# A change to a kernel

A Trainium2 kernel in raw Bass for eight cores. Each change is traced through the code before it is run; then its result is given, and at the end why.

## The inputs

From the reference program:

~~~python
kernel_name = 'mk_seq_preln_d1_jaxref_2048_50e964'
def setup_inputs(seed: int = 0):
    np.random.seed(seed)
    _w = jnp.asarray
    def _L0_attn_setup():
        import jax, jax.numpy as jnp
        import numpy as np
        EPS = 1e-06
        def rms_norm(x, weight):
            xf = x.astype(jnp.float32)
            normed = xf * jax.lax.rsqrt(jnp.mean(xf * xf, axis=-1, keepdims=True) + EPS)
            return normed.astype(x.dtype) * weight
        B, S, E = (2, 4096, 2048)
        H, D, M = (16, 128, 1024)
        key = jax.random.key(seed)
        ks = jax.random.split(key, 8)
        std = 0.02
        return {'query_input': jax.random.normal(ks[0], (B, S, E), dtype=jnp.float32), 'W_in': jax.random.normal(ks[1], (H * D, E), dtype=jnp.float32) * std, 'W_q': jax.random.normal(ks[2], (D, D), dtype=jnp.float32) * std, 'W_k': jax.random.normal(ks[3], (D, D), dtype=jnp.float32) * std, 'W_v': jax.random.normal(ks[4], (D, D), dtype=jnp.float32) * std, 'stored_patterns': jax.random.normal(ks[5], (H, M, D), dtype=jnp.float32) * std, 'norm_query_w': jnp.ones((E,), dtype=jnp.float32), 'norm_retrieved_w': jnp.ones((H * D,), dtype=jnp.float32), 'beta': jnp.asarray(1.0, dtype=jnp.float32)}
    _L0_attn_in = _L0_attn_setup()
    def _L0_ffn_setup():
        import jax, jax.numpy as jnp
        import numpy as np
        HIDDEN = 2048
        INTER = 8192
        B, S = (4, 1024)
        def _qmatmul(x, w_int8, scale):
            y = jnp.einsum('bsh,ho->bso', x, w_int8.astype(x.dtype))
            return y * scale
        key = jax.random.key(seed)
        ks = jax.random.split(key, 7)
        x = jax.random.normal(ks[0], (B, S, HIDDEN), dtype=jnp.float32)
        w_gate = jax.random.randint(ks[1], (HIDDEN, INTER), -128, 128, dtype=jnp.int32).astype(jnp.int8)
        w_up = jax.random.randint(ks[2], (HIDDEN, INTER), -128, 128, dtype=jnp.int32).astype(jnp.int8)
        w_down = jax.random.randint(ks[3], (INTER, HIDDEN), -128, 128, dtype=jnp.int32).astype(jnp.int8)
        s_gate = jax.random.uniform(ks[4], (INTER,), dtype=jnp.float32) * 0.02 + 0.001
        s_up = jax.random.uniform(ks[5], (INTER,), dtype=jnp.float32) * 0.02 + 0.001
        s_down = jax.random.uniform(ks[6], (HIDDEN,), dtype=jnp.float32) * 0.02 + 0.001
        return {'x': x, 'w_gate': w_gate, 'w_up': w_up, 'w_down': w_down, 's_gate': s_gate, 's_up': s_up, 's_down': s_down}
    _L0_ffn_in = _L0_ffn_setup()
    _d = {
        "L0_attn_query_input": _L0_attn_in["query_input"],
        "L0_attn_W_in": _L0_attn_in["W_in"],
        "L0_attn_W_q": _L0_attn_in["W_q"],
        "L0_attn_W_k": _L0_attn_in["W_k"],
        "L0_attn_W_v": _L0_attn_in["W_v"],
        "L0_attn_stored_patterns": _L0_attn_in["stored_patterns"],
        "L0_attn_norm_query_w": _L0_attn_in["norm_query_w"],
        "L0_attn_norm_retrieved_w": _L0_attn_in["norm_retrieved_w"],
        "L0_attn_beta": _L0_attn_in["beta"],
        "L0_ffn_w_gate": _L0_ffn_in["w_gate"],
        "L0_ffn_w_up": _L0_ffn_in["w_up"],
        "L0_ffn_w_down": _L0_ffn_in["w_down"],
        "L0_ffn_s_gate": _L0_ffn_in["s_gate"],
        "L0_ffn_s_up": _L0_ffn_in["s_up"],
        "L0_ffn_s_down": _L0_ffn_in["s_down"],
    }
    _x0 = _d["L0_attn_query_input"]
    _d["L0_attn_query_input"] = jax.random.normal(jax.random.fold_in(jax.random.key(seed), 1), (2, 4096, 2048), dtype=_x0.dtype)
    del _x0
    return _d
~~~

## The kernel

This version passes the check below. Parts that the changes do not touch are left out, as marked.

~~~python
import numpy as np
from contextlib import ExitStack
import concourse.bass as bass
import concourse.mybir as mybir
from concourse.bass_utils import run_bass_kernel_spmd
F32 = mybir.dt.float32
BF16 = mybir.dt.bfloat16
I8 = mybir.dt.int8
I32 = mybir.dt.int32
U8 = mybir.dt.uint8
AF = mybir.ActivationFunctionType
ALU = mybir.AluOpType
NCORE = 8
T = 1024
NT = 8
HT = 512
E = 2048
EC = 16
H = 16
D = 128
M = 1024
MC = 8
II = 8192
IC = 64
NQ = 4
EPS_LN = 1e-5
EPS_RMS = 1e-6
O_KT = 0
O_V = 32768
VW = 130
O_ET = 66048
O_PJ = 82432
O_A = 84480
O_NS = 117248
O_PAT = 125440
O_FUSE = 0
O_SG = 131072
O_NQT = 133632
O_X = 166400
O_T3 = 182784
O_WR = 184832
O_W = 193024
ARENA = 209408
A_ONLY = 10
N_HALF = 14
class Lane:
    def __init__(self, sem):
        self.sem = sem
        self.n = 0
        self.ops = []
        self.seen = {}
    def wait(self, *toks):
        for tok in toks:
            if tok is None:
                continue
            sem, val = tok
            if self.seen.get(id(sem), 0) >= val:
                continue
            self.seen[id(sem)] = val
            self.ops.append(lambda En, s=sem, v=val: En.wait_ge(s, v))
    def do(self, fn, *toks):
        self.wait(*toks)
        self.ops.append(fn)
    def tick(self, fn, *toks):
        self.wait(*toks)
        self.n += 1
        self.ops.append(lambda En, fn=fn, s=self.sem: fn(En).then_inc(s, 1))
        return (self.sem, self.n)
class Slot:
    def __init__(self, sem):
        self.sem = sem
        self.n = 0
    def dma(self, lane, dst, src, *toks):
        lane.wait(*toks)
        self.n += 16
        lane.ops.append(lambda En, d=dst, s=src, h=self.sem: En.dma_start(out=d, in_=s).then_inc(h, 16))
        return (self.sem, self.n)
def _build_nc():
    nc = bass.Bass("TRN2", target_bir_lowering=False)
    def din(name, shape, dt):
        return nc.dram_tensor(name, shape, dt, kind="ExternalInput").ap()
    x_d = din("x", [NT, 128, E], F32)
# ... lines 83 to 91 left out
    out_d = nc.dram_tensor("out", [NT, 128, E], F32, kind="ExternalOutput").ap()
    x1sp_d = nc.dram_tensor("x1sp", [NT, 128, E], F32, kind="ExternalOutput").ap()
    ctx = ExitStack()
    with ctx:
        def sb(name, cols, dt):
            return ctx.enter_context(nc.sbuf_tensor(name, [128, cols], dt))
        AR = sb("arena", ARENA, U8)
        ARb = AR.bitcast(BF16)
        ARf = AR.bitcast(F32)
        mats = sb("mats_s", 512, BF16)
        wk, wq, wvT, ident = [mats[:, i * 128:(i + 1) * 128] for i in range(4)]
        gm = sb("gm_s", 128, BF16)
        cols = sb("cols_s", 1 + EC + 2 * IC, F32)
        beta = cols[:, 0:1]
        nqw = cols[:, 1:1 + EC]
        sgc = cols[:, 1 + EC:1 + EC + IC]
        suc = cols[:, 1 + EC + IC:1 + EC + 2 * IC]
        bsig = sb("bsig_s", 1, F32)
        rs = sb("rs_s", 16, F32)
        bns = sb("bns_s", 4 * 24, F32)
        mv1 = sb("mv1_s", NT * 2, F32)
        u1 = sb("u1_s", NT * 2, F32)
        r1 = sb("r1_s", NT * 2, F32)
        c1 = sb("c1_s", NT * 4, F32)
        ic2 = sb("ic2_s", NT, F32)
        e2 = sb("e2_s", NT, F32)
        ssm = sb("ssm_s", NT, F32)
        rq = sb("rq_s", NT, F32)
        mv2 = sb("mv2_s", NT * 2, F32)
        r2 = sb("r2_s", NT, F32)
        n2 = sb("n2_s", NT, F32)
        nwa = sb("nwa_s", 8, F32)
        nwb = sb("nwb_s", 8, F32)
        npa = sb("npa_s", 8, F32)
        npb = sb("npb_s", 8, F32)
        def bv(off, n):
            return ARb[:, off // 2: off // 2 + n]
        def fv(off, n):
            return ARf[:, off // 4: off // 4 + n]
        PS = ctx.enter_context(nc.psum_tensor("PS", [128, 4096], F32))
        PSb = PS.bitcast(BF16)
        def sem(name):
            return ctx.enter_context(nc.semaphore(name))
# ... lines 135 to 138 left out
        sp = Lane(sem("sp"))
        s_cols = Slot(sem("dcols"))
        s_mats = Slot(sem("dmats"))
        s_x = [Slot(sem("dx%d" % i)) for i in range(4)]
# ... lines 143 to 145 left out
        s_spill = [Slot(sem("dsp%d" % i)) for i in range(NT)]
# ... lines 147 to 150 left out
        s_out = [Slot(sem("dout%d" % i)) for i in range(4)]
        def bank(b, n=512, at=0):
            return PS[:, b * 512 + at: b * 512 + at + n]
        bank_free = [[] for _ in range(8)]
        xb = [fv(O_X, 2048), fv(O_X + 8192, 2048), fv(O_A + 16384, 2048), fv(O_A + 24576, 2048)]
        xg = [fv(O_X, 2048), fv(O_X + 8192, 2048), fv(O_PAT, 2048)]
        ns = [bv(O_NS, 2048), bv(O_NS + 4096, 2048)]
        wb = [bv(O_W + i * 4096, 2048) for i in range(4)]
        patb = [bv(O_PAT + i * 2048, 1024) for i in range(2)]
        kT = bv(O_KT, 16384)
        v3 = bv(O_V, H * MC * VW).rearrange("p (g c) -> p g c", c=VW)
        eT = [bv(O_ET + i * 8192, 4096) for i in range(2)]
        pj = [bv(O_PJ + i * 1024, 512) for i in range(2)]
        A = bv(O_A, NT * E)
        A3 = A.rearrange("p (j c) -> p j c", c=E)
        nqT = [bv(O_NQT + hf * 16384, 8192).rearrange("p (ec t) -> p ec t", t=HT) for hf in range(2)]
        x1T = nqT
        ssq = fv(O_T3, NT * H)
        ssq3 = ssq.rearrange("p (j h) -> p j h", h=H)
        junk = bv(O_T3 + 512, 128)
        wr = fv(O_WR, 2048)
        t_x = [None] * NT
        t_cols = s_cols.dma(act, cols[:], cols_d)
        t_mats = s_mats.dma(pool, mats[:], mats_d)
        for j in range(4):
            t_x[j] = s_x[j].dma(sp, xb[j], x_d[j])
        t_bsig = act.tick(lambda En: En.activation(bsig[:], beta, AF.Sigmoid), t_cols)
        t_ones = dve.tick(lambda En: En.memset(v3[:, :, D:VW], 1.0))
        slots = [(0, h) for h in range(A_ONLY)]
        for h in range(A_ONLY, H):
            slots += [(0, h), (1, h)]
        slots += [(1, h) for h in list(range(8, A_ONLY)) + list(range(8))]
        NS = len(slots)
        w_heads = []
        w_index = []
        for hf, h in slots:
            if not w_heads or w_heads[-1] != h:
                w_heads.append(h)
            w_index.append(len(w_heads) - 1)
        e_heads = []
        for hf, h in slots:
            if h not in e_heads:
                e_heads.append(h)
        t_w = {}
        w_done = {}
        t_pat = {}
        pat_done = {}
        def load_w(n):
            if n < len(w_heads) and n not in t_w:
                t_w[n] = s_w[n % 4].dma(pool, wb[n % 4], win_d[w_heads[n]], w_done.get(n - 4))
        def load_pat(n):
            if n < H and n not in t_pat:
                t_pat[n] = s_pat[n % 2].dma(pool, patb[n % 2], patT_d[e_heads[n]], pat_done.get(n - 2))
        t_wr = s_wr.dma(sp, wr, wr_d)
        pool.wait(t_x[0])
        load_pat(0)
        load_w(0)
        pool.wait(t_x[3])
        load_pat(1)
        load_w(1)
        def newton(dst, src, n, tok, eng):
            def op(f, e=eng):
                def run():
                    tok[0] = e.tick(f, tok[0])
                return run
            ops = [op(lambda En: En.tensor_scalar(dst.bitcast(I32), src.bitcast(I32), -0.5, 1597463007.0,
                                                  ALU.mult, ALU.add), dve)]
            if eng is dve:
                ya, yb = nwa[:, 0:n], nwb[:, 0:n]
                for _ in range(3):
                    ops += [op(lambda En: En.tensor_tensor(ya, dst, dst, ALU.mult)),
                            op(lambda En: En.scalar_tensor_tensor(yb, ya, -0.5, src, ALU.mult, ALU.mult)),
                            op(lambda En: En.scalar_tensor_tensor(dst, yb, 1.5, dst, ALU.add, ALU.mult))]
            else:
                ya, yb = npa[:, 0:n], npb[:, 0:n]
                for _ in range(3):
                    ops += [op(lambda En: En.tensor_tensor(ya, dst, dst, ALU.mult)),
                            op(lambda En: En.tensor_tensor(yb, ya, src, ALU.mult)),
                            op(lambda En: En.tensor_scalar(ya, yb, -0.5, 1.5, ALU.mult, ALU.add)),
                            op(lambda En: En.tensor_tensor(dst, ya, dst, ALU.mult))]
            return ops
        def run_all(fs):
            for f in fs:
                f()
        def moments(xt, k, mv, i0, i1, *toks):
            st = bns[:, k * 24:(k + 1) * 24]
            dve.wait(*toks)
            for i in range(i0, i1):
                t = dve.tick(lambda En, i=i: En.bn_stats(st[:, i * 6:(i + 1) * 6],
                                                         xt[:, i * 512:(i + 1) * 512]))
            if i1 == 4:
                t = dve.tick(lambda En: En.bn_aggr(mv, st), t)
            return t
        t_c1 = [None] * NT
        t_nqs = [None] * NT
        nsfree = [None, None]
        t_nqT = [[], []]
        def ln_in(j, i0=0, i1=4):
            u, mv = u1[:, 2 * j:2 * j + 2], mv1[:, 2 * j:2 * j + 2]
            t = moments(xb[j % 4], j % 4, mv, i0, i1, t_x[j])
            if i1 < 4:
                return None
            dve.do(lambda En: En.tensor_scalar(u[:, 0:1], mv[:, 1:2], EPS_LN, None, ALU.add), t)
            return dve.tick(lambda En: En.tensor_scalar(u[:, 1:2], mv[:, 1:2], 1.0 + EPS_RMS,
                                                        EPS_RMS * EPS_LN, ALU.mult, ALU.add), t)
        def ln_cols(j, t):
            mv, r, c = mv1[:, 2 * j:2 * j + 2], r1[:, 2 * j:2 * j + 2], c1[:, 4 * j:4 * j + 4]
            t_nb = dve.tick(lambda En: En.tensor_scalar(c[:, 0:1], mv[:, 0:1], r[:, 1:2], -1.0,
                                                        ALU.mult, ALU.mult), t)
            dve.do(lambda En: En.tensor_scalar(c[:, 1:2], mv[:, 0:1], r[:, 0:1], -1.0, ALU.mult, ALU.mult))
            t_c1[j] = dve.tick(lambda En: En.tensor_scalar(c[:, 2:3], r[:, 0:1], 1.0, None, ALU.add))
            return t_nb
        def ln_more(j, n):
            t = dve.tick(lambda En: En.reciprocal(ic2[:, j:j + n], c13[:, j:j + n, 2]), *t_c1[j:j + n])
            t_ic2[j // 4] = dve.tick(lambda En: En.scalar_tensor_tensor(e2[:, j:j + n], ic2[:, j:j + n], EPS_LN,
                                                                  ic2[:, j:j + n], ALU.mult, ALU.mult), t)
        t_ic2 = [None, None]
        c13 = c1[:].rearrange("p (j c) -> p j c", c=4)
        def ln_apply(j, t_nb):
            r, c = r1[:, 2 * j:2 * j + 2], c1[:, 4 * j:4 * j + 4]
            if j >= 4:
                t_nqs[j] = pool.tick(lambda En: En.tensor_scalar(ns[j % 2], xb[j % 4], r[:, 1:2], c[:, 0:1],
                                                                 ALU.mult, ALU.add), t_nb, t_x[j], nsfree[j % 2])
                return
            t_nqs[j] = act.tick(lambda En: En.activation(ns[j % 2], xb[j % 4], AF.Identity, bias=c[:, 0:1],
                                                         scale=r[:, 1:2]), t_nb, t_x[j], nsfree[j % 2])
        def transposed(b, src, k0, n, *toks):
            pb = PSb[:, b * 1024: b * 1024 + n * 128]
            pe.wait(*bank_free[b], *toks)
            for i in range(n):
                f = lambda En, i=i: En.transpose(pb[:, i * 128:(i + 1) * 128],
                                                 src[:, (k0 + i) * 128:(k0 + i + 1) * 128], ident)
                if i < n - 1:
                    pe.do(f)
                else:
                    t = pe.tick(f)
            return pb.rearrange("p (k t) -> p k t", t=128), t
        def nqT_part(j, k0, n, b, eng=dve):
            pb, t = transposed(b, ns[j % 2], k0, n, t_nqs[j], t_mats)
            if k0 + n == EC:
                nsfree[j % 2] = t
            hf, o = j // 4, (j % 4) * 128
            if eng is dve:
                w3 = nqw[:, k0:k0 + n].unsqueeze(2).to_broadcast([128, n, 128])
                t = dve.tick(lambda En: En.tensor_tensor(nqT[hf][:, k0:k0 + n, o:o + 128], pb, w3, ALU.mult),
                             t, t_cols)
            else:
                act.wait(t)
                for i in range(n):
                    t = act.tick(lambda En, i=i: En.activation(nqT[hf][:, k0 + i, o:o + 128], pb[:, i, :], AF.Identity,
                                                               scale=nqw[:, k0 + i:k0 + i + 1]))
            bank_free[b] = [t]
            t_nqT[hf].append(t)
        def first_rows():
            t_s = [None] * 4
            for j in range(4):
                u, r = u1[:, 2 * j:2 * j + 2], r1[:, 2 * j:2 * j + 2]
                t = ln_in(j)
                t = dve.tick(lambda En, u=u: En.reciprocal(u, u), t)
                t_s[j] = act.tick(lambda En, u=u, r=r: En.sqrt(r, u), t)
                if j >= 1:
                    nqT_part(j - 1, 0, 8, 2 * ((j - 1) % 2))
                t_nb = ln_cols(j, t_s[j])
                ln_apply(j, t_nb)
                if j >= 1:
                    nqT_part(j - 1, 8, 8, 2 * ((j - 1) % 2) + 1, act)
                if j == 1:
                    t = pe.tick(lambda En: En.matmul(bank(7, 128), wk, wq, start=True, stop=True), t_mats)
                    tg[0] = dve.tick(lambda En: En.tensor_scalar(gm[:], bank(7, 128), bsig[:, 0:1], None, ALU.mult),
                                     t, t_bsig)
                    bank_free[7] = [tg[0]]
                if j == 2:
                    kv(0, 0, act, 4)
                    kv(0, 1, act, 5)
            nqT_part(3, 0, 8, 2)
            nqT_part(3, 8, 8, 3, act)
            kv(0, 2, dve, 6)
            kv(0, 3, dve, 7)
        def second_rows():
            jobs = {(1, 1): [lambda: ln_more(0, 4)]}
            def at(s, p, f):
                jobs.setdefault((s, p), []).append(f)
            tk = {}
            def nw(jj, part):
                if part == 0:
                    d, u = r1[:, 2 * jj:2 * jj + 4], u1[:, 2 * jj:2 * jj + 4]
                    tk[jj] = [tk[jj + 1]]
                    run_all(newton(d, u, 4, tk[jj], pool))
                else:
                    t = tk[jj][0]
                    for j in (jj, jj + 1):
                        tk[j] = ln_cols(j, t)
                    if jj == 6:
                        ln_more(4, 4)
            def stats(j, i0, i1):
                tk[j] = ln_in(j, i0, i1)
            for j, s, p in ((4, 2, 0), (5, 2, 2), (6, 4, 0), (7, 5, 0)):
                at(s, p, lambda j=j: stats(j, 0, 2))
                at(s, p + 1, lambda j=j: stats(j, 2, 4))
            for jj, s in ((4, 3), (6, 6)):
                at(s, 0, lambda jj=jj: nw(jj, 0))
                at(s, 2, lambda jj=jj: nw(jj, 1))
            for j, s, p in ((4, 3, 2), (5, 3, 3), (6, 6, 3), (7, 7, 1)):
                at(s, p, lambda j=j: ln_apply(j, tk[j]))
            for j, k0, s, p in ((4, 0, 4, 2), (4, 8, 4, 3), (5, 0, 5, 2), (5, 8, 6, 2),
                                (6, 0, 7, 2), (6, 8, 8, 2), (7, 0, 8, 3), (7, 8, 9, 2)):
                at(s, p, lambda j=j, k0=k0: nqT_part(j, k0, 8, 6))
            return jobs
        t_kT = {}
        tg = [None]
        t_v = {}
        def kv(n, c, eng, b=7):
            h = e_heads[n]
            pat = patb[n % 2]
            pe.wait(t_pat[n], tg[0], *bank_free[b])
            if c < 2:
                t = pe.tick(lambda En: En.matmul(bank(b), gm[:], pat[:, c * 512:(c + 1) * 512],
                                                 start=True, stop=True))
                dst = kT[:, h * M + c * 512: h * M + (c + 1) * 512]
                src = bank(b)
            else:
                for i in range(4):
                    mc = (c - 2) * 4 + i
                    f = lambda En, i=i, mc=mc: En.matmul(bank(b, 128, i * 128), pat[:, mc * 128:(mc + 1) * 128],
                                                         wvT, start=True, stop=True)
                    if i < 3:
                        pe.do(f)
                    else:
                        t = pe.tick(f)
                g = h * MC + (c - 2) * 4
                dst = v3[:, g:g + 4, 0:D]
                src = bank(b).rearrange("p (g d) -> p g d", d=D)
            if c == 3:
                pat_done[n] = t
                load_pat(n + 2)
                if n == 0:
                    load_w(2)
                    load_w(3)
            if eng is act:
                t = act.tick(lambda En: En.activation(dst, src, AF.Copy), t)
            else:
                t = dve.tick(lambda En: En.tensor_copy(dst, src), t)
            bank_free[b] = [t]
            (t_kT if c < 2 else t_v).setdefault(h, []).append(t)
        t_pj = {}
        def proj(s, k0, k1):
            hf, h = slots[s]
            n = w_index[s]
            if k0 == 0:
                pe.wait(t_w[n], *t_nqT[hf], *bank_free[6])
            w = wb[n % 4]
            for ec in range(k0, k1):
                f = lambda En, ec=ec: En.matmul(bank(6), w[:, ec * 128:(ec + 1) * 128], nqT[hf][:, ec, :],
                                                start=(ec == 0), stop=(ec == EC - 1))
                if ec < EC - 1:
                    pe.do(f)
            if k1 == EC:
                t = pe.tick(f)
                if s + 1 == NS or w_index[s + 1] != n:
                    w_done[n] = t
                    load_w(n + 4)
                t_pj[s] = dve.tick(lambda En: En.tensor_copy(pj[s % 2], bank(6)), t)
                bank_free[6] = [t_pj[s]]
        t_exp = {}
        def scores(s, p):
            hf, h = slots[s]
            b = 2 * (p % 2)
            pe.wait(t_pj[s], t_kT[h][p // 2], *bank_free[b], *bank_free[b + 1])
            for i in range(2):
                mc = 2 * p + i
                f = lambda En, i=i, mc=mc: En.matmul(bank(b + i), kT[:, h * M + mc * 128: h * M + (mc + 1) * 128],
                                                     pj[s % 2], start=True, stop=True)
                if i == 0:
                    pe.do(f)
                else:
                    t = pe.tick(f)
            t = act.tick(lambda En: En.activation(eT[s % 2][:, p * 1024:(p + 1) * 1024], bank(b, 1024), AF.Exp), t)
            bank_free[b] = [t]
            bank_free[b + 1] = [t]
            t_exp[s] = t
        t_A = [None, None]
        t_sq = [None, None]
        t_junk = [None]
        def values(s, j):
            hf, h = slots[s]
            b = 4 + j // 2
            o = (j % 2) * 132
            if j % 2 == 0:
                pe.wait(*bank_free[b])
            pe.wait(t_exp[s], *t_v[h], t_ones)
            for mc in range(MC):
                f = lambda En, mc=mc: En.matmul(bank(b, 129, o),
                                                eT[s % 2][:, mc * 512 + j * 128: mc * 512 + (j + 1) * 128],
                                                v3[:, h * MC + mc, 0:129], start=(mc == 0), stop=(mc == MC - 1))
                if mc < MC - 1:
                    pe.do(f)
                else:
                    t = pe.tick(f)
            if j % 2 == 1:
                u3 = bank(b, 264).rearrange("p (j c) -> p j c", c=132)
                j0 = hf * 4 + j - 1
                i0 = 4 * (s % 4) + j - 1
                r = rs[:, i0:i0 + 2]
                t = dve.tick(lambda En: En.reciprocal(r, u3[:, :, 128]), t)
                hs = slice(h * 128, (h + 1) * 128)
                dve.wait(t, t_wr, *(t_nqs if hf else t_nqs[:4]))
                for i in range(2):
                    ta = dve.tick(lambda En, i=i: En.scalar_tensor_tensor(
                        A3[:, j0 + i, hs], u3[:, i, 0:128], r[:, i:i + 1], wr[:, hs], ALU.mult, ALU.mult))
                t_A[hf] = ta
                for i in range(2):
                    t = act.tick(lambda En, i=i: En.activation(junk, u3[:, i, 0:128], AF.Square, scale=r[:, i:i + 1],
                                                               accum_out=ssq3[:, j0 + i, h:h + 1]), ta, t_junk[0])
                    t_junk[0] = t
                bank_free[b] = [t]
                t_sq[hf] = t
        t_spill = [None] * NT
        t_x1T = [[], []]
        t_x1n = [None] * NT
        def load_x(j, *toks):
            t_x[j] = s_xg[j % 3].dma(sp, xg[j % 3], x_d[j], *toks)
        def x1T_part(hf, j, k0, b):
            pb, t = transposed(b, ns[j % 2], k0, 8, t_x1n[j])
            if k0 == 8:
                nsfree[j % 2] = t
            o = (j % 4) * 128
            t = dve.tick(lambda En: En.tensor_copy(x1T[hf][:, k0:k0 + 8, o:o + 128], pb), t)
            bank_free[b] = [t]
            t_x1T[hf].append(t)
        def rows_g(hf, banks, eng):
            j0 = hf * 4
            js = [j0 + i for i in range(4)]
            plan = []
            tok = {}
            def at(pos, *fs):
                plan.extend((pos, f) for f in fs)
            q, m = rq[:, j0:j0 + 4], ssm[:, j0:j0 + 4]
            s3 = ssq3[:, j0:j0 + 4, :]
            t_rq = [None]
            def mean():
                t = t_sq[hf]
                for n in (8, 4, 2):
                    t = dve.tick(lambda En, n=n: En.tensor_tensor(s3[:, :, 0:n], s3[:, :, 0:n], s3[:, :, n:2 * n],
                                                                  ALU.add), t)
                t = dve.tick(lambda En: En.tensor_tensor(m, s3[:, :, 0], s3[:, :, 1], ALU.add), t)
                t_rq[0] = dve.tick(lambda En: En.tensor_scalar(m, m, 1.0 / E, EPS_RMS, ALU.mult, ALU.add), t)
            def ratio():
                t_rq[0] = dve.tick(lambda En: En.tensor_tensor(q, q, ic2[:, j0:j0 + 4], ALU.mult), t_rq[0], t_ic2[hf])
            at(0, mean, *newton(q, m, 4, t_rq, eng))
            at(3, ratio)
            def summed(j, hh):
                x = xg[j % 3]
                cs = slice(hh * 1024, (hh + 1) * 1024)
                tok[(j, hh)] = dve.tick(lambda En: En.scalar_tensor_tensor(
                    x[:, cs], A3[:, j, cs], rq[:, j:j + 1], x[:, cs], ALU.mult, ALU.add), t_x[j], t_rq[0])
                if hh == 1:
                    t_spill[j] = s_spill[j].dma(sp, x1sp_d[j], x, tok[(j, 1)])
            def stats(j, hh):
                x, st, mv = xg[j % 3], bns[:, (j % 4) * 24:(j % 4) * 24 + 24], mv2[:, 2 * j:2 * j + 2]
                u = u1[:, 2 * j:2 * j + 1]
                dve.wait(tok[(j, hh)])
                for i in (2 * hh, 2 * hh + 1):
                    t = dve.tick(lambda En, i=i: En.bn_stats(st[:, i * 6:(i + 1) * 6], x[:, i * 512:(i + 1) * 512]))
                if hh == 1:
                    t = dve.tick(lambda En: En.bn_aggr(mv, st), t)
                    tok[j] = [dve.tick(lambda En: En.tensor_scalar(u, mv[:, 1:2], e2[:, j:j + 1], None, ALU.add), t)]
            def root(j):
                run_all(newton(r2[:, j:j + 1], u1[:, 2 * j:2 * j + 1], 1, tok[j], eng))
            def shift(j):
                mv = mv2[:, 2 * j:2 * j + 2]
                tok[j][0] = dve.tick(lambda En: En.scalar_tensor_tensor(
                    n2[:, j:j + 1], mv[:, 0:1], -1.0, r2[:, j:j + 1], ALU.mult, ALU.mult), tok[j][0])
            def x1n(j):
                t_x1n[j] = act.tick(lambda En: En.activation(ns[j % 2], xg[j % 3], AF.Identity,
                                                             bias=n2[:, j:j + 1], scale=r2[:, j:j + 1]),
                                    tok[j][0], nsfree[j % 2])
                if j + 3 < NT:
                    load_x(j + 3, t_spill[j], t_x1n[j])
            for i, j in enumerate(js):
                p0 = 4 + 6 * i
                for k, f in enumerate((summed, summed, stats, stats)):
                    at(p0 + (0, 2, 3, 5)[k], lambda f=f, j=j, k=k: f(j, k % 2))
                at(p0 + 5, lambda j=j: root(j))
                at(p0 + 8, lambda j=j: shift(j))
                at(p0 + 9, lambda j=j: x1n(j))
                for k, k0 in ((11, 0), (13, 8)):
                    at(p0 + k, lambda j=j, k0=k0: x1T_part(hf, j, k0, banks[(k0 // 8) % len(banks)]))
            return sorted(plan, key=lambda e: e[0])
        first_rows()
        for j in range(4, NT):
            t_x[j] = s_x[j % 4].dma(sp, xb[j % 4], x_d[j], t_nqs[j - 4], t_w[2 if j < 6 else 3])
        proj(0, 0, EC)
        jobs = second_rows()
        side = []
        for s in range(NS):
            hf, h = slots[s]
            if s == NS - A_ONLY:
                for j in range(3):
                    load_x(j, t_nqs[NT - 1], pat_done[H - 1])
                side = rows_g(0, [7], pool)
            nxt = None
            if s + 1 < NS and slots[s + 1][0] == 0:
                nxt = e_heads.index(slots[s + 1][1])
            for p in range(4):
                scores(s, p)
                if s + 1 < NS and p < 2:
                    proj(s + 1, 8 * p, 8 * p + 8)
                if nxt is not None:
                    kv(nxt, p, act if p % 2 else dve)
                if s > 0:
                    values(s - 1, p)
# ... lines 562 to 570 left out
        NI = len(items)
# ... lines 572 to 576 left out
        def load_gu(i):
            if i >= NI:
                return
            ic = items[i][0]
            a, b = (2 * i) % 4, (2 * i) % 4 + 1
            if i < 2:
                n0 = len(w_heads)
                f0 = [w_done[n] for n in range(n0 - 4, n0)]
            else:
                f0 = [up_done[i - 2]]
            t_wg[i] = (s_w[a].dma(pool, wb[a], wg_d[ic], *f0), s_w[b].dma(pool, wb[b], wu_d[ic], *f0))
        load_gu(0)
        load_gu(1)
        def item(i, late=None):
            ic, hfs = items[i]
            nh = len(hfs)
            if nh == 1:
                bg = 2 * (i % 2)
                bu = bg + 1
            else:
                bg = 4 * (i % 2)
                bu = bg + 2
            wg, wu = wb[(2 * i) % 4], wb[(2 * i) % 4 + 1]
            for k, (b0, w) in enumerate(((bg, wg), (bu, wu))):
                pe.wait(t_wg[i][k])
                for n, hf in enumerate(hfs):
                    pe.wait(*bank_free[b0 + n], *t_x1T[hf])
                    for hc in range(EC):
                        f = lambda En, n=n, hf=hf, hc=hc, b0=b0, w=w: En.matmul(
                            bank(b0 + n), w[:, hc * 128:(hc + 1) * 128], x1T[hf][:, hc, :],
                            start=(hc == 0), stop=(hc == EC - 1))
                        if n == nh - 1 and hc == EC - 1:
                            t = pe.tick(f)
                        else:
                            pe.do(f)
                if k == 0:
                    t_g = t
                    if late is not None:
                        late()
                else:
                    t_u = t
            up_done[i] = t_u
            load_gu(i + 2)
            z = (i % 2) if i < 2 * N_HALF + 4 else 2 + i % 2
            sg = sgs[z][:, 0:512 * nh]
            t_s = act.tick(lambda En: En.activation(sg, bank(bg, 512 * nh), AF.Silu, scale=sgc[:, ic:ic + 1]),
                           t_g, t_cols, sg_free[z], pv_done[0])
            c0 = hfs[0] * 512
            t = dve.tick(lambda En: En.scalar_tensor_tensor(fuse[:, ic, c0:c0 + 512 * nh], bank(bu, 512 * nh),
                                                            suc[:, ic:ic + 1], sg, ALU.mult, ALU.mult), t_u, t_s, t_cols)
            sg_free[z] = t
            for n in range(nh):
                bank_free[bg + n] = [t_s]
                bank_free[bu + n] = [t]
            t_fuse[ic] = t
        pv_done = [None]
        def tail_values():
            for j in range(4):
                values(NS - 1, j)
            pv_done[0] = (pe.sem, pe.n)
        for i in range(NI):
            if i == 0:
                item(0, tail_values)
            else:
                if i == N_HALF:
                    assert not side
                    t_gend = (dve.sem, dve.n)
                item(i)
                while side and side[0][0] <= 3 * i:
                    side.pop(0)[1]()
        sdt = fv(O_WR, 2048)
        wdb = [bv(O_X + i * 4096, 2048) for i in range(3)] + [bv(O_NQT + i * 4096, 2048) for i in range(5)]
        xr = [fv(O_NQT + 20480 + i * 2048, 512) for i in range(4)]
        ob = [fv(O_X + 12288, 512), fv(O_X + 14336, 512), fv(O_NQT + 28672, 512), fv(O_NQT + 30720, 512)]
        h_end = up_done[NI - 1]
        g_end = t_x1n[5:] + t_spill[5:]
        t_sd = s_sd.dma(sp, sdt, sd_d, t_gend)
        NG = NQ * 16
        t_wd = {}
        wd_done = {}
        def load_wd(g):
            if g < NG and g not in t_wd:
                toks = [wd_done.get(g - 8)]
                if g < 8:
                    toks += g_end if g < 3 else [h_end]
                t_wd[g] = s_wd[g % 8].dma(pool, wdb[g % 8], wd_d[g // 16, g % 16], *toks)
# ... lines 663 to 670 left out
        def load_xr(k):
            if k < len(pairs):
                q, j = pairs[k]
                t_xr[k] = s_xr[k % 4].dma(act, xr[k % 4], x1sp_d[j][:, q * 512:(q + 1) * 512],
                                          t_spill[j], ep.get(k - 4), h_end)
# ... lines 676 to 678 left out
        def residual(k):
            if k < len(pairs) and k not in t_res:
                j = pairs[k][1]
                t_res[k] = act.tick(lambda En: En.activation(xr[k % 4], xr[k % 4], AF.Identity,
                                                             bias=c1[:, 4 * j + 1:4 * j + 2],
                                                             scale=c1[:, 4 * j + 2:4 * j + 3]), t_xr[k])
            return t_res.get(k)
        def epilogue(k, t):
            q, j = pairs[k]
            o = ob[k % 4]
            t = dve.tick(lambda En: En.tensor_tensor(o, bank(j), sdt[:, q * 512:(q + 1) * 512], ALU.mult),
                         t, t_sd, t_out.get(k - 4), h_end, *g_end)
            bank_free[j] = [t]
            t = dve.tick(lambda En: En.tensor_tensor(o, o, xr[k % 4], ALU.add), t, residual(k))
            ep[k] = t
            t_out[k] = s_out[k % 4].dma(sp, out_d[j][:, q * 512:(q + 1) * 512], o, t)
            residual(k + 1)
            load_xr(k + 4)
        def down(q, g, j, c):
            ic = g * 4 + c
            return lambda En: En.matmul(bank(j), fuse[:, ic, j * 128:(j + 1) * 128],
                                        wdb[(q * 16 + g) % 8][:, c * 512:(c + 1) * 512],
                                        start=(ic == 0), stop=(ic == IC - 1))
        for q in range(NQ):
            for g in range(14):
                pe.wait(t_wd[q * 16 + g], *[t_fuse[g * 4 + c] for c in range(4)])
                for j in jorder:
                    if g == 0:
                        pe.wait(*bank_free[j])
                    for c in range(4):
                        if j == jorder[-1] and c == 3:
# ... lines 710 to 712 left out
                load_wd(q * 16 + g + 8)
            pe.wait(t_wd[q * 16 + 14], t_wd[q * 16 + 15], *t_fuse[56:])
            for k, j in enumerate(jorder):
                for g in (14, 15):
# ... lines 717 to 726 left out
        for k in range(len(pairs) - 4, len(pairs)):
            sp.wait(t_out[k])
        blk = ctx.enter_context(nc.Block())
        blk.tensor(lambda En: [f(En) for f in pe.ops])
# ... lines 731 to 735 left out
_NC_CACHE = [None]
def _get_nc():
    if _NC_CACHE[0] is None:
        _NC_CACHE[0] = _build_nc()
    return _NC_CACHE[0]
def _prepare(L0_attn_query_input, L0_attn_W_in, L0_attn_W_q, L0_attn_W_k, L0_attn_W_v,
# ... lines 742 to 744 left out
    def f32(a):
        return np.asarray(a, dtype=np.float32)
    x = np.ascontiguousarray(f32(L0_attn_query_input))
    B, S, E_ = x.shape
# ... lines 749 to 756 left out
    wr = np.ascontiguousarray(np.broadcast_to(f32(L0_attn_norm_retrieved_w), (128, E)))
# ... lines 758 to 768 left out
        in_maps.append(dict(shared, x=xs))
    return in_maps, (B, S, E_)
def kernel(**inputs):
    in_maps, (B, S, E_) = _prepare(**inputs)
    nc = _get_nc()
    res = run_bass_kernel_spmd(nc, in_maps, core_ids=list(range(NCORE)))
    outs = [np.asarray(res.results[c]["out"], dtype=np.float32).reshape(T, E_) for c in range(NCORE)]
    return np.concatenate(outs, axis=0).reshape(B, S, E_)
~~~

## The check

Each version is built for the chip and then run in the instruction-level simulator with its race detector on. The run must end, and the outputs must be finite and agree with the reference within bounds. A version can fail by a data race, a semaphore race, a deadlock, NaN or inf, wrong values, a read of memory that it has not written, or a refusal by the build. The simulator fills memory that was never written with NaN and refuses most reads of bytes that still belong to an earlier tile.

## Change 1, to the kernel above

~~~diff
--- before.py
+++ after.py
@@ -107,6 +107,7 @@
         sgc = cols[:, 1 + EC:1 + EC + IC]
         suc = cols[:, 1 + EC + IC:1 + EC + 2 * IC]
         bsig = sb("bsig_s", 1, F32)
+        warm = sb("warm_s", 2, F32)
         rs = sb("rs_s", 16, F32)
         bns = sb("bns_s", 4 * 24, F32)
         mv1 = sb("mv1_s", NT * 2, F32)
@@ -116,6 +117,7 @@
         ic2 = sb("ic2_s", NT, F32)
         e2 = sb("e2_s", NT, F32)
         ssm = sb("ssm_s", NT, F32)
+        ssq = sb("ssq_s", 2 * NT, F32)
         rq = sb("rq_s", NT, F32)
         mv2 = sb("mv2_s", NT * 2, F32)
         r2 = sb("r2_s", NT, F32)
@@ -165,16 +167,17 @@
         A3 = A.rearrange("p (j c) -> p j c", c=E)
         nqT = [bv(O_NQT + hf * 16384, 8192).rearrange("p (ec t) -> p ec t", t=HT) for hf in range(2)]
         x1T = nqT
-        ssq = fv(O_T3, NT * H)
-        ssq3 = ssq.rearrange("p (j h) -> p j h", h=H)
-        junk = bv(O_T3 + 512, 128)
+        t3 = fv(O_T3, 512)
+        aw = [fv(O_T3, 256), fv(O_T3 + 1024, 256)]
         wr = fv(O_WR, 2048)
         t_x = [None] * NT
         t_cols = s_cols.dma(act, cols[:], cols_d)
         t_mats = s_mats.dma(pool, mats[:], mats_d)
         for j in range(4):
             t_x[j] = s_x[j].dma(sp, xb[j], x_d[j])
+        t_warm = [dve.tick(lambda En: En.memset(warm[:], 1.0))]
         t_bsig = act.tick(lambda En: En.activation(bsig[:], beta, AF.Sigmoid), t_cols)
+        t_warm[0] = act.tick(lambda En: En.sqrt(warm[:, 1:2], warm[:, 0:1]), t_warm[0])
         t_ones = dve.tick(lambda En: En.memset(v3[:, :, D:VW], 1.0))
         slots = [(0, h) for h in range(A_ONLY)]
         for h in range(A_ONLY, H):
@@ -205,9 +208,6 @@
         pool.wait(t_x[0])
         load_pat(0)
         load_w(0)
-        pool.wait(t_x[3])
-        load_pat(1)
-        load_w(1)
         def newton(dst, src, n, tok, eng):
             def op(f, e=eng):
                 def run():
@@ -244,7 +244,7 @@
         t_c1 = [None] * NT
         t_nqs = [None] * NT
         nsfree = [None, None]
-        t_nqT = [[], []]
+        t_nqT = [{0: [], 8: []}, {0: [], 8: []}]
         def ln_in(j, i0=0, i1=4):
             u, mv = u1[:, 2 * j:2 * j + 2], mv1[:, 2 * j:2 * j + 2]
             t = moments(xb[j % 4], j % 4, mv, i0, i1, t_x[j])
@@ -268,12 +268,8 @@
         c13 = c1[:].rearrange("p (j c) -> p j c", c=4)
         def ln_apply(j, t_nb):
             r, c = r1[:, 2 * j:2 * j + 2], c1[:, 4 * j:4 * j + 4]
-            if j >= 4:
-                t_nqs[j] = pool.tick(lambda En: En.tensor_scalar(ns[j % 2], xb[j % 4], r[:, 1:2], c[:, 0:1],
-                                                                 ALU.mult, ALU.add), t_nb, t_x[j], nsfree[j % 2])
-                return
-            t_nqs[j] = act.tick(lambda En: En.activation(ns[j % 2], xb[j % 4], AF.Identity, bias=c[:, 0:1],
-                                                         scale=r[:, 1:2]), t_nb, t_x[j], nsfree[j % 2])
+            t_nqs[j] = pool.tick(lambda En: En.tensor_scalar(ns[j % 2], xb[j % 4], r[:, 1:2], c[:, 0:1],
+                                                             ALU.mult, ALU.add), t_nb, t_x[j], nsfree[j % 2])
         def transposed(b, src, k0, n, *toks):
             pb = PSb[:, b * 1024: b * 1024 + n * 128]
             pe.wait(*bank_free[b], *toks)
@@ -300,7 +296,7 @@
                     t = act.tick(lambda En, i=i: En.activation(nqT[hf][:, k0 + i, o:o + 128], pb[:, i, :], AF.Identity,
                                                                scale=nqw[:, k0 + i:k0 + i + 1]))
             bank_free[b] = [t]
-            t_nqT[hf].append(t)
+            t_nqT[hf][k0].append(t)
         def first_rows():
             t_s = [None] * 4
             for j in range(4):
@@ -308,8 +304,10 @@
                 t = ln_in(j)
                 t = dve.tick(lambda En, u=u: En.reciprocal(u, u), t)
                 t_s[j] = act.tick(lambda En, u=u, r=r: En.sqrt(r, u), t)
+                if j == 3:
+                    act.do(lambda En: En.activation(warm[:, 1:2], warm[:, 0:1], AF.Exp), t_warm[0])
                 if j >= 1:
-                    nqT_part(j - 1, 0, 8, 2 * ((j - 1) % 2))
+                    nqT_part(j - 1, 0, 8, 2 * ((j - 1) % 2), act if j == 2 else dve)
                 t_nb = ln_cols(j, t_s[j])
                 ln_apply(j, t_nb)
                 if j >= 1:
@@ -320,12 +318,12 @@
                                      t, t_bsig)
                     bank_free[7] = [tg[0]]
                 if j == 2:
-                    kv(0, 0, act, 4)
-                    kv(0, 1, act, 5)
+                    load_pat(1)
+                    load_w(1)
+            for c in range(4):
+                kv(0, c, dve, 4 + c)
             nqT_part(3, 0, 8, 2)
             nqT_part(3, 8, 8, 3, act)
-            kv(0, 2, dve, 6)
-            kv(0, 3, dve, 7)
         def second_rows():
             jobs = {(1, 1): [lambda: ln_more(0, 4)]}
             def at(s, p, f):
@@ -397,9 +395,11 @@
             hf, h = slots[s]
             n = w_index[s]
             if k0 == 0:
-                pe.wait(t_w[n], *t_nqT[hf], *bank_free[6])
+                pe.wait(t_w[n], *bank_free[6])
             w = wb[n % 4]
             for ec in range(k0, k1):
+                if ec % 8 == 0:
+                    pe.wait(*t_nqT[hf][ec])
                 f = lambda En, ec=ec: En.matmul(bank(6), w[:, ec * 128:(ec + 1) * 128], nqT[hf][:, ec, :],
                                                 start=(ec == 0), stop=(ec == EC - 1))
                 if ec < EC - 1:
@@ -429,8 +429,6 @@
             bank_free[b + 1] = [t]
             t_exp[s] = t
         t_A = [None, None]
-        t_sq = [None, None]
-        t_junk = [None]
         def values(s, j):
             hf, h = slots[s]
             b = 4 + j // 2
@@ -452,23 +450,23 @@
                 i0 = 4 * (s % 4) + j - 1
                 r = rs[:, i0:i0 + 2]
                 t = dve.tick(lambda En: En.reciprocal(r, u3[:, :, 128]), t)
-                hs = slice(h * 128, (h + 1) * 128)
-                dve.wait(t, t_wr, *(t_nqs if hf else t_nqs[:4]))
-                for i in range(2):
-                    ta = dve.tick(lambda En, i=i: En.scalar_tensor_tensor(
-                        A3[:, j0 + i, hs], u3[:, i, 0:128], r[:, i:i + 1], wr[:, hs], ALU.mult, ALU.mult))
-                t_A[hf] = ta
-                for i in range(2):
-                    t = act.tick(lambda En, i=i: En.activation(junk, u3[:, i, 0:128], AF.Square, scale=r[:, i:i + 1],
-                                                               accum_out=ssq3[:, j0 + i, h:h + 1]), ta, t_junk[0])
-                    t_junk[0] = t
+                t = dve.tick(lambda En: En.tensor_tensor(A3[:, j0:j0 + 2, h * 128:(h + 1) * 128], u3[:, :, 0:128],
+                                                         r.unsqueeze(2).to_broadcast([128, 2, 128]), ALU.mult),
+                             t, *(t_nqs if hf else t_nqs[:4]))
                 bank_free[b] = [t]
-                t_sq[hf] = t
+                t_A[hf] = t
         t_spill = [None] * NT
         t_x1T = [[], []]
         t_x1n = [None] * NT
         def load_x(j, *toks):
             t_x[j] = s_xg[j % 3].dma(sp, xg[j % 3], x_d[j], *toks)
+        def squares(j, c, *toks):
+            n = 1024
+            t = act.tick(lambda En: En.activation(ns[j % 2][:, 0:n], A3[:, j, c * n:(c + 1) * n], AF.Square,
+                                                  accum_out=ssq[:, 2 * j + c:2 * j + c + 1]), nsfree[j % 2], *toks)
+            nsfree[j % 2] = t
+            t_ssq[(j, c)] = t
+        t_ssq = {}
         def x1T_part(hf, j, k0, b):
             pb, t = transposed(b, ns[j % 2], k0, 8, t_x1n[j])
             if k0 == 8:
@@ -485,65 +483,110 @@
             def at(pos, *fs):
                 plan.extend((pos, f) for f in fs)
             q, m = rq[:, j0:j0 + 4], ssm[:, j0:j0 + 4]
-            s3 = ssq3[:, j0:j0 + 4, :]
+            s2 = ssq[:, 2 * j0:2 * j0 + 8].rearrange("p (j c) -> p j c", c=2)
             t_rq = [None]
             def mean():
-                t = t_sq[hf]
-                for n in (8, 4, 2):
-                    t = dve.tick(lambda En, n=n: En.tensor_tensor(s3[:, :, 0:n], s3[:, :, 0:n], s3[:, :, n:2 * n],
-                                                                  ALU.add), t)
-                t = dve.tick(lambda En: En.tensor_tensor(m, s3[:, :, 0], s3[:, :, 1], ALU.add), t)
+                t = dve.tick(lambda En: En.tensor_tensor(m, s2[:, :, 0], s2[:, :, 1], ALU.add),
+                             *[t_ssq[(j, c)] for j in js for c in (0, 1)])
                 t_rq[0] = dve.tick(lambda En: En.tensor_scalar(m, m, 1.0 / E, EPS_RMS, ALU.mult, ALU.add), t)
             def ratio():
                 t_rq[0] = dve.tick(lambda En: En.tensor_tensor(q, q, ic2[:, j0:j0 + 4], ALU.mult), t_rq[0], t_ic2[hf])
-            at(0, mean, *newton(q, m, 4, t_rq, eng))
-            at(3, ratio)
-            def summed(j, hh):
+            for i, j in enumerate(js):
+                at(i // 2, lambda j=j: squares(j, 1 - hf, t_A[hf]))
+            at(2, mean, *newton(q, m, 4, t_rq, eng))
+            at(4, ratio)
+            def weighted(j, c):
+                cs = slice(c * 256, (c + 1) * 256)
+                tok[("w", c % 2)] = pool.tick(lambda En: En.tensor_tensor(aw[c % 2], A3[:, j, cs], wr[:, cs], ALU.mult),
+                                              t_A[hf], t_wr, tok.get(("s", c % 2)))
+            def summed_w(j, c):
                 x = xg[j % 3]
-                cs = slice(hh * 1024, (hh + 1) * 1024)
-                tok[(j, hh)] = dve.tick(lambda En: En.scalar_tensor_tensor(
-                    x[:, cs], A3[:, j, cs], rq[:, j:j + 1], x[:, cs], ALU.mult, ALU.add), t_x[j], t_rq[0])
-                if hh == 1:
-                    t_spill[j] = s_spill[j].dma(sp, x1sp_d[j], x, tok[(j, 1)])
-            def stats(j, hh):
+                cs = slice(c * 256, (c + 1) * 256)
+                tok[("s", c % 2)] = dve.tick(lambda En: En.scalar_tensor_tensor(
+                    x[:, cs], aw[c % 2], rq[:, j:j + 1], x[:, cs], ALU.mult, ALU.add),
+                    t_x[j], t_rq[0], tok[("w", c % 2)])
+                if c % 2 == 1:
+                    ended(j, c // 2, tok[("s", 1)])
+            def summed(j, c):
+                x = xg[j % 3]
+                cs = slice(c * 512, (c + 1) * 512)
+                t = dve.tick(lambda En: En.scalar_tensor_tensor(
+                    t3, A3[:, j, cs], rq[:, j:j + 1], wr[:, cs], ALU.mult, ALU.mult), t_rq[0], t_wr, tok.get("t3"))
+                tok["t3"] = dve.tick(lambda En: En.tensor_tensor(x[:, cs], x[:, cs], t3, ALU.add), t_x[j], t)
+                ended(j, c, tok["t3"])
+            def ended(j, c, t):
+                tok[(j, c)] = t
+                if c == 3:
+                    t_spill[j] = s_spill[j].dma(sp, x1sp_d[j], xg[j % 3], t)
+            def stats(j, c):
                 x, st, mv = xg[j % 3], bns[:, (j % 4) * 24:(j % 4) * 24 + 24], mv2[:, 2 * j:2 * j + 2]
                 u = u1[:, 2 * j:2 * j + 1]
-                dve.wait(tok[(j, hh)])
-                for i in (2 * hh, 2 * hh + 1):
-                    t = dve.tick(lambda En, i=i: En.bn_stats(st[:, i * 6:(i + 1) * 6], x[:, i * 512:(i + 1) * 512]))
-                if hh == 1:
+                t = dve.tick(lambda En: En.bn_stats(st[:, c * 6:(c + 1) * 6], x[:, c * 512:(c + 1) * 512]), tok[(j, c)])
+                if c == 3:
                     t = dve.tick(lambda En: En.bn_aggr(mv, st), t)
                     tok[j] = [dve.tick(lambda En: En.tensor_scalar(u, mv[:, 1:2], e2[:, j:j + 1], None, ALU.add), t)]
-            def root(j):
-                run_all(newton(r2[:, j:j + 1], u1[:, 2 * j:2 * j + 1], 1, tok[j], eng))
-            def shift(j):
-                mv = mv2[:, 2 * j:2 * j + 2]
-                tok[j][0] = dve.tick(lambda En: En.scalar_tensor_tensor(
-                    n2[:, j:j + 1], mv[:, 0:1], -1.0, r2[:, j:j + 1], ALU.mult, ALU.mult), tok[j][0])
+            def root(j, n):
+                u = u1[:, 2 * j:2 * j + 2 * n].rearrange("p (j c) -> p j c", c=2)[:, :, 0]
+                tok[j][0] = tok[j + n - 1][0]
+                run_all(newton(r2[:, j:j + n], u, n, tok[j], eng))
+                mv = mv2[:, 2 * j:2 * j + 2 * n].rearrange("p (j c) -> p j c", c=2)[:, :, 0]
+                def shift():
+                    t = dve.tick(lambda En: En.scalar_tensor_tensor(n2[:, j:j + n], mv, -1.0, r2[:, j:j + n],
+                                                                    ALU.mult, ALU.mult), tok[j][0])
+                    for i in range(n):
+                        tok[j + i] = [t]
+                return shift
             def x1n(j):
+                if hf == 0:
+                    squares(j + 4, 1, t_A[1])
                 t_x1n[j] = act.tick(lambda En: En.activation(ns[j % 2], xg[j % 3], AF.Identity,
                                                              bias=n2[:, j:j + 1], scale=r2[:, j:j + 1]),
                                     tok[j][0], nsfree[j % 2])
                 if j + 3 < NT:
                     load_x(j + 3, t_spill[j], t_x1n[j])
-            for i, j in enumerate(js):
-                p0 = 4 + 6 * i
-                for k, f in enumerate((summed, summed, stats, stats)):
-                    at(p0 + (0, 2, 3, 5)[k], lambda f=f, j=j, k=k: f(j, k % 2))
-                at(p0 + 5, lambda j=j: root(j))
-                at(p0 + 8, lambda j=j: shift(j))
-                at(p0 + 9, lambda j=j: x1n(j))
-                for k, k0 in ((11, 0), (13, 8)):
-                    at(p0 + k, lambda j=j, k0=k0: x1T_part(hf, j, k0, banks[(k0 // 8) % len(banks)]))
+            def x1T_of(j, pos):
+                for k, k0 in enumerate((0, 8)):
+                    at(pos[k], lambda k0=k0: x1T_part(hf, j, k0, banks[(k0 // 8) % len(banks)]))
+            shifts = {}
+            if hf == 0:
+                for j, p0 in zip(js, (5, 11, 19, 25)):
+                    for c in range(8):
+                        at(p0 - 1 + c // 2, lambda j=j, c=c: weighted(j, c))
+                        at(p0 + c // 2, lambda j=j, c=c: summed_w(j, c))
+                    for c in range(4):
+                        at(p0 + c + 1, lambda j=j, c=c: stats(j, c))
+                for j, p0 in ((j0, 16), (j0 + 2, 30)):
+                    at(p0, lambda j=j: shifts.update({j: root(j, 2)}))
+                    at(p0 + 3, lambda j=j: shifts[j]())
+                for j, p0, pos in ((j0, 19, (21, 22)), (j0 + 1, 20, (23, 24)), (j0 + 2, 33, (35, 36)),
+                                   (j0 + 3, 34, (37, 38))):
+                    at(p0, lambda j=j: x1n(j))
+                    x1T_of(j, pos)
+            else:
+                for i, j in enumerate(js):
+                    p0 = 6 + 6 * i
+                    for c in range(4):
+                        at(p0 + (0, 0, 2, 2)[c], lambda j=j, c=c: summed(j, c))
+                        at(p0 + (3, 3, 4, 4)[c], lambda j=j, c=c: stats(j, c))
+                    at(p0 + 5, lambda j=j: root(j, 1)())
+                    at(p0 + 8, lambda j=j: x1n(j))
+                    x1T_of(j, (p0 + 10, p0 + 12))
             return sorted(plan, key=lambda e: e[0])
         first_rows()
-        for j in range(4, NT):
-            t_x[j] = s_x[j % 4].dma(sp, xb[j % 4], x_d[j], t_nqs[j - 4], t_w[2 if j < 6 else 3])
+        def load_late(j):
+            t_x[j] = s_x[j % 4].dma(sp, xb[j % 4], x_d[j], t_nqs[j - 4], t_w[j - 2])
+        load_late(4)
+        load_late(5)
         proj(0, 0, EC)
         jobs = second_rows()
+        for j, p in ((6, 1), (7, 3)):
+            jobs.setdefault((1, p), []).append(lambda j=j: load_late(j))
         side = []
         for s in range(NS):
             hf, h = slots[s]
+            if h == A_ONLY and hf == 0:
+                for j in range(4):
+                    jobs.setdefault((s + j, 3), []).append(lambda j=j, t=t_A[0]: squares(j, 0, t))
             if s == NS - A_ONLY:
                 for j in range(3):
                     load_x(j, t_nqs[NT - 1], pat_done[H - 1])
~~~

### Trace

1. The diff in order.
 - Adds `warm` (2 fp32 columns) and `ssq` (16 fp32 columns). The old `ssq`, `ssq3` and `junk` in O_T3 become `t3` (512 fp32) and `aw` (2 x 256 fp32).
 - A memset, a Sqrt and later an Exp act on `warm`.
 - `load_pat(1)` and `load_w(1)` move into `first_rows` at j == 2.
 - `t_nqT` becomes dicts keyed 0 and 8, and `proj` waits on them at ec 0 and 8.
 - `ln_apply` always runs on pool.
 - One `nqT_part` moves to act, and kv(0,c) goes to banks 4..7 on dve.
 - `values` writes unweighted A with one `tensor_tensor`. `squares` on act computes the sums, using `ns` as scratch.
 - `rows_g` gets `weighted`/`summed_w` (hf 0), `summed` through `t3` (hf 1), paired roots and new positions.
 - x loads 4..7 become `load_late`, with 6 and 7 as jobs. Four `squares` jobs start at slot 10.

2. Space. The arena is 209408 bytes. The small tensors before the change are mats 1024, gm 256, cols 580, bsig 4, rs 64, bns 384, mv1/u1/r1 192, c1 128, ic2/e2/ssm/rq 128, mv2 64, r2/n2 64 and the four Newton buffers 128. They total 3016, which gives 212424. Adding 8 + 64 gives 212496, against about 208 KiB (the Trainium skill's SBUF page: 224 KiB less 16 KiB of scratch). Rounding every tensor to 32 bytes gives 212576. It fits.

3. `warm`. Dve writes both columns before either read. Sqrt waits on the memset token, and Exp waits on the Sqrt tick while rewriting column 1. Nobody reads column 1. Closed.

4. Can a lane block for ever? Every wait is built from a token already emitted, and each lane runs in emission order, so emission order is a valid schedule. What remains is whether each token exists when used. `load_late(4)` and `load_late(5)` need `t_w[2]` and `t_w[3]`, which kv(0,3) sets. `load_late(6)` at (1,1) needs `t_w[4]`: proj(0,0,EC) sets `w_done[0]` and calls `load_w(4)`. `load_late(7)` at (1,3) needs `t_w[5]`: proj(1) ends at s=0, p=1. Statistics of rows 6 and 7 come at (4,0) and (5,0), after both loads. No KeyError and no cycle.

5. Does the SP wait on `t_w[4]` race with later increments of the same semaphore? It waits for s_w[0] >= 32. `load_w(8)` raises it to 48 but waits `w_done[4]`, a PE tick behind `pe.wait(t_w[4])`. The value 32 is therefore reached by load 4 alone. `t_w[5]` behaves the same way.

6. `ln_apply` on pool for j < 4. It reads r[:,1:2], written by act's sqrt. Dve waits `t_s[j]` in `ln_cols` before ticking `t_nb`, and pool waits `t_nb`, so the order carries. xb is covered by `t_x[j]`. ns[0] for j=2 waits nsfree[0], set by nqT_part(0,8) during j=1; ns[1] for j=3 waits the one from j=2. All operands are in SBUF, so pool may take them.

7. nqT_part(1,0,8,2,act): act already waited `t_cols` for bsig, and `act.wait(t)` covers the transposes. kv(0,0..3) use banks 4..7; bank 7 is gated by tg[0] and bank 6 is then released to proj(0). nqT_part(3) uses banks 2 and 3 behind their `bank_free` tokens.

8. `proj` waits. The split waits on `t_nqT[hf][0]` and `[8]`. For s=0 each holds four tokens, as parts 0..3 were all emitted. For s=11, the first hf 1 slot, proj starts at (10,0); part (7,0) was emitted at (8,3) and (7,8) at (9,2). Transposes into bank 6 occur at p 2 or 3, outside the accumulation at p 0 and 1.

9. `values`. The output is [128,2,128], `u3[:, :, 0:128]` is the only PSUM input, and r is a zero-step SBUF broadcast of the same shape. `t` covers r, and the reciprocal waited on PE. `bank_free[b]` is the product's tick, after both bank reads. Rows 4..7 of A overlie xb[2] and xb[3]; hf 1 waits all `t_nqs`.

10. `squares` tokens. NS = 10+12+10 = 32. At s=10, `t_A[0]` comes from values(8,3), so heads 0..7 (columns 0:1024) are complete, while values(9) writes columns from 1152. At s=22 the hf 0 heads up to 15 ended in slot 21, so columns 1024:2048 are ready. x1n(0) at position 19 is slot 26; hf 1 heads 8 and 9 (slots 22, 23) are finished, and the concurrent writes are below column 1024. rows_g(1) squares run after item 1, hence after `tail_values`. All eight `t_ssq` keys of each half exist before `mean` at position 2.

11. `ns` as scratch. The first job at (10,3) waits nsfree[0], whose PE tick came from row 6; ns[1] was last freed by row 7 at (9,2). In hf 0, x1n(0) uses ns[0] with transposes at 21 and 22, and x1n(1) uses ns[1] with 23 and 24. x1n(2) at 33 and x1n(3) at 34 find both freed. The hf 1 squares follow 36 and 38. In hf 1, x1n(4) is at 14 with its last transpose at 18, and x1n(6) at 26. Each write waits on nsfree.

12. The `aw` pair. For p0=5, W0,W1 are at 4; S0,S1,W2,W3 at 5; S2,S3,W4,W5 at 6; S6,S7 at 8. The sort is stable and keeps S0 ahead of W2, so W2 waits S0's token and S2 waits W2's. The next row begins at 10. In hf 1, `t3` overlies `aw`, but its pool writes were already waited on by dve, and its readers are dve's own earlier ops, which the first `summed` covers by waiting `t_rq[0]`, a later dve tick. Each `summed` waits the preceding `tok["t3"]`.

13. Statistics and roots. stats(1,3) is at 15 and root(0,2) at 16; stats(3,3) is at 29 and root(2,2) at 30. Shifts at 19 and 33 are inserted before x1n there. Pool Newton scratch is reused only after dve waited the previous chain. The strided u and mv views have shape [128,n], matching r2 and n2, and the bitcast keeps four-byte elements.

14. x buffers. x1n(0) at 19 issues load_x(3) behind spill 0 and its own act read; bn_stats is covered by its tok. S for row 3 begins at 25. In hf 1, x1n(4) at 14 loads row 7, used at 24. The last position is 38 for hf 0, within 10 slots x 4. For hf 1 it is 24+12=36, and 3*13=39 drains it before the assertion. The lines popping hf 0's plan and placing `sgs` are left out.

15. Arithmetic. Squares sum unweighted A, two halves divided by E. hf 0 adds (A*wr)*rq and hf 1 adds A*rq*wr; both match the earlier formula up to bf16 rounding of A. `wr` is replaced by sd only behind `t_gend`, after dve consumed pool's products.

16. Weighing: no fault was followed to a failure. The riskiest new access is act's scratch write to `ns` in `squares`, closed by `nsfree[j % 2]` being both waited and replaced. Residual risk sits in the near-full SBUF and the left-out lines. The forecast is a pass.

Verdict before the run: it passes the check (chance of passing: 87 in 100).

### Result

The version failed with a data race.

~~~text
RaceCondition: Single-core race (core 0)
WRITE(arena) without proper synchronization with prior op READ(arena) that updates dsp5 to 16, but this WRITE only waited on dsp5 >= 0. The prior op is SDMA packets on HWDGE queue of SP (qSPDynamicHW) engines 0,1,2,3,4,5,6,7,8,9,10,11,12,13,14,15 (#22 on engine 0).
Prior Instruction I-11288 :  SP DMACopy out=[dt.float32@x1sp_set+1310720:[[2048, 128], [1, 2048]]] in=[dt.float32@arena_set+31360:[[52352, 128], [1, 2048]]] queue=qSPDynamicHW mode=Copy oob_is_err=True cce_op=AluOpType.bypass single_packet=False ant_dge_precooked=True  update:S[dsp5]+=16
Current Instruction I-9616 : ACT Activation out=[dt.bfloat16@arena_set+65536:[[104704, 128], [1, 1024]]] in=[dt.float32@PS_set+2048:[[4096, 128], [1, 1024]], 0, dt.float32@cols_s_set+36:[[145, 128], [1, 1]], 0] func=ActivationFunctionType.Silu  update:S[act]++1
~~~

## Trying a fix

The prior op is row 5's spill: x1sp+1310720 is 5*128*2048, and fp32 offset 31360 is byte 125440, O_PAT, so it reads xg[2]. The ACT write starts at byte 131072, O_SG, inside that row; cols 36 is sgc[19], likely item 33 in sgs[3]. ACT never waited dsp5. Before the change spill 5 (position 12) preceded load_x(7) (x1n(4), position 13) on SP's queue; in one ring a later write follows an earlier read, so dve's wait for row 7 covered it. With `p0 = 6 + 6 * i` and x1n at `p0 + 8`, both fall at 14, and the stable sort puts x1n(4) first. A repair must order spill 5 before ACT's write; waiting dsp5 there needs no ring order, and later fuse writes over xg[2] follow through t_s.

~~~diff
--- before.py
+++ after.py
@@ -664,5 +664,5 @@
             sg = sgs[z][:, 0:512 * nh]
             t_s = act.tick(lambda En: En.activation(sg, bank(bg, 512 * nh), AF.Silu, scale=sgc[:, ic:ic + 1]),
-                           t_g, t_cols, sg_free[z], pv_done[0])
+                           t_g, t_cols, sg_free[z], pv_done[0], t_spill[5] if z > 1 else None)
             c0 = hfs[0] * 512
             t = dve.tick(lambda En: En.scalar_tensor_tensor(fuse[:, ic, c0:c0 + 512 * nh], bank(bu, 512 * nh),
~~~

The Silu into sgs[2] or sgs[3] now waits dsp5 >= 16, the full count of its only DMA, and dve's fuse writes for chunks 61 to 63 follow through t_s. The spill is emitted long before item 32, so no cycle arises, and no space is added. Rows 6 and 7 are guarded by g_end. What remains is a second fault behind the first, in the late overlays or left-out lines; those traced are ordered, so a pass is likely. Chance of passing: 88 in 100.

The patched version passed the check.

The run confirms that a wait for dsp5 ahead of the late Silus removes the race; the patched version was not run on a chip. It cures the fault and keeps the whole change. The places of `sgs` and the item number were guesses at left-out lines. "ACT never waited dsp5" is too wide: `load_xr` waits for `t_spill[j]` on that lane, but after the items. Putting x1n back at `p0 + 9` would restore the old issue order instead, untested.

## Why change 1 failed

The Trainium skill's DMA page decides it: within one queue of one SDMA engine, a later completion guarantees that earlier descriptors have finished reading. Spill 5 and load 7 each cover 128 partitions and so run on the same 16 engines. Before the change load 7, issued after spill 5 and waited for by row 7's consumers, gave that guarantee to everything behind them. Issued first, it says nothing of the spill's read. On a chip nothing orders the two either; a late spill would store Silu bytes in `x1sp`.

The trace in hindsight. Step 14 fell short. It says "x1n(4) at 14 loads row 7, used at 24", but never places spill 5, which `summed(5, 3)` issues at 12+2 = 14, after that load. It checked reuse of `xg` by loads only and not by the Silu scratch. The printed constants show that `O_PAT` plus one row of 8192 bytes ends beyond `O_SG`. `t_spill[5]` is waited for only through `g_end` and in `load_xr`, both used after the items.

Step 14 called the placement of `sgs` left out and stopped there, although `O_SG` and the missing wait in `item` are printed. Step 16 then named `ns` as the riskiest access and forecast a pass, which the first run refuted. Recounting the byte sums of step 2 and the positions in steps 11 to 13 gives the same numbers.

To carry over. When positions in a plan of queued work move, list each DMA read whose token has no direct waiter before its bytes are reused, and check whether its only cover was a later DMA on the same queue and the same engines, and whether that DMA is still issued after it and waited for before the reuse. Compare byte ranges of arena views that carry different offset names.
